# A change to a kernel

A Trainium2 kernel in raw Bass. Each change is traced through the code before it is run; then its result is given, and at the end why.

## The inputs

From the reference program:

~~~python
kernel_name = 'mk_prb_d1_jaxref_r8_3d8673'
~~~

The reference program's inputs, by name, type and shape:

~~~text
L0_attn_x: float32 [2, 1024, 256]
L0_attn_qkv_w: float32 [16, 48]
L0_attn_conv_w0: float32 [8, 1, 3, 3]
L0_attn_conv_b0: float32 [8]
L0_attn_conv_w1: float32 [8, 1, 3, 3]
L0_attn_conv_b1: float32 [8]
L0_attn_proj_w: float32 [16, 16]
L0_attn_proj_b: float32 [16]
L0_attn_ln_w: float32 [16]
L0_attn_ln_b: float32 [16]
L0_ffn_gate_weight: float32 [16, 256]
L0_ffn_e_score_correction_bias: float32 [16]
L0_ffn_gate_proj: float32 [16, 176, 256]
L0_ffn_up_proj: float32 [16, 176, 256]
L0_ffn_down_proj: float32 [16, 256, 176]
L0_ffn_shared_gate_w: float32 [352, 256]
L0_ffn_shared_up_w: float32 [352, 256]
L0_ffn_shared_down_w: float32 [256, 352]
~~~

## The kernel

This version passes the check below. Parts that the changes do not touch are left out, as marked.

~~~python
from contextlib import ExitStack
import concourse.bass as bass
from concourse import mybir
F32 = mybir.dt.float32
F32R = mybir.dt.float32r
I32 = mybir.dt.int32
ALU = mybir.AluOpType
ACT = mybir.ActivationFunctionType
AX = mybir.AxisListType
P = 128
B = 2
ROWS = 1024
H = 256
KT = H // P
T = B * ROWS
C = 16
TOK = H // C
WIN = 8
HD = C // 2
NE = 16
TOP = 6
I = 176
# ... lines 23 to 25 left out
BT = T // NBLK
# ... lines 27 to 33 left out
NT = T * TOP // P + NE - 1
RT = NT + 1
# ... lines 36 to 44 left out
WINDOW_OPS = (41, 41, 41, 41)
AHEAD = 16
SENT_BY = 32
MARKS = (5, 9, 12, 14, 15, 16)
PARTS = 7
READY = {0: MARKS[0] * TOP, MARKS[0] * TOP - NE + 1: MARKS[1] * TOP, MARKS[1] * TOP - NE + 1: TOK * TOP}
DONE = {first: min(mark * TOP + NE - 1, NT) for first, mark in zip((0,) + MARKS[1:], MARKS[1:])}
C_QKV, C_PROJ, C_GATE = 0, 3 * C, 4 * C
C_ROW = C_GATE + KT * NE
R_BIAS, R_LNW, R_LNB, R_PB, R_CW, R_CB = 0, NE, NE + C, NE + 2 * C, NE + 3 * C, NE + 3 * C + 6 * HD
# ... lines 55 to 79 left out
FETCHES = tuple((first, last, k) for first, last in GROUPS for k in range(TOP))
# ... lines 81 to 88 left out
def fetched(n):
    return sum(last - first for first, last, _ in (FETCHES[m] for m in range(n + 1) if place_of(m) == place_of(n)))
# ... lines 91 to 112 left out
def build(nc, x, wall, wexp, consts, out):
    ctx = ExitStack()
    with ctx:
# ... lines 116 to 124 left out
        def sem(name):
            return ctx.enter_context(nc.semaphore(name))
        xn_dram = nc.dram_tensor("xn_dram", [T, H], F32).ap()
        xs_dram = nc.dram_tensor("xs_dram", [NT * P, XW], F32).ap()
        y_dram = nc.dram_tensor("y_dram", [NT * P, H], F32).ap()
# ... lines 130 to 183 left out
        wrec_at = cursor[0]
        wrec = at("wrec", [P, NE * REC])
        after_w, cursor[0] = cursor[0], wrec_at + TAIL * REC * 4
        sil_at = cursor[0]
        sil = at("sil", [P, 2, BT])
        in_lo = at("in_lo", [P, 2, BT], F32R, sil_at)
        tri = at("tri", [P, P], F32R)
        all1 = at("all1", [P, P], F32R)
        selm = at("selm", [P, (TOK + len(MARKS)) * NE], F32R)
        ediag = at("ediag", [P, P], F32R)
        whole = at("whole", [P, (len(MARKS) + 1) * NE], I32)
        assert cursor[0] <= after_w, cursor[0] - after_w
        cursor[0] = after_w
        assert cursor[0] <= 229344, cursor[0]
        guA = [ctx.enter_context(nc.psum_tensor(f"gate{i}", [P, BT], F32)) for i in range(2)]
        guB = [ctx.enter_context(nc.psum_tensor(f"up{i}", [P, BT], F32)) for i in range(2)]
        ps_y = ctx.enter_context(nc.psum_tensor("ps_y", [P, TILES * H], F32))
        misc = [ctx.enter_context(nc.psum_tensor(f"misc{i}", [P, 512], F32)) for i in range(2)]
        x_in = [sem(f"x_in{i}") for i in range(len(XCHUNKS))]
        cst_in, xn_out = sem("cst_in"), sem("xn_out")
        first_zeros, more_zeros = sem("first_zeros"), sem("more_zeros")
        xn_in, out_sp, out_act, w_in, tail_in = sem("xn_in"), sem("out_sp"), sem("out_act"), sem("w_in"), sem("tail_in")
        raw_in = [sem(f"raw_in{i}") for i in range(SHARED)]
        sent = [sem(f"sent{i}") for i in range(LANES)]
        xg_in = [sem(f"xg_in{i}") for i in range(RING)]
        put = [sem(f"put{i}") for i in range(YRING)]
        got = [sem(f"got{i}") for i in range(PLACES)]
        added = sem("added")
        masks, zeros, gen, stat = sem("masks"), sem("zeros"), sem("gen"), sem("stat")
        rstd_ok, shift_ok, xn_ok = sem("rstd_ok"), sem("shift_ok"), sem("xn_ok")
        proj_ok, gw_ok, blk_ok, tp, hi_ok, lo_ok = sem("proj_ok"), sem("gw_ok"), sem("blk_ok"), sem("tp"), sem("hi_ok"), sem("lo_ok")
        logit_ps, sig_in, sig_ok = sem("logit_ps"), sem("sig_in"), sem("sig_ok")
        qkv_ps, qkv_ok, qkv_odd = sem("qkv_ps"), sem("qkv_ok"), sem("qkv_odd")
        tables, tri_ok, sel_ok, prefix_ps, ediag_ok, erow_ps, rows_ok = (
            sem("tables"), sem("tri_ok"), sem("sel_ok"), sem("prefix_ps"), sem("ediag_ok"), sem("erow_ps"), sem("rows_ok"))
        slots_ok, weights_ok, norm_ok = sem("slots_ok"), sem("weights_ok"), sem("norm_ok")
        wsplit_hi, wsplit_lo = sem("wsplit_hi"), sem("wsplit_lo")
# ... lines 221 to 229 stand in the diff
        row = cst[:, C_ROW:CONSTS]
        begins = sc[:, 0:5 * (PARTS + 1) * NE].rearrange("p (n e) -> p n e", n=5)
        seg = sc[:, HD * P - TOK * NE:]
        xw = xrow[:, :].rearrange("p (c w) -> p c w", w=XW)
        attT = qkv[:, 0:4096].rearrange("p (m h r) -> p m h r", h=2, m=16)
        Z = qkv[:, 4096:8192]
        xn2 = qkv[:, 8192:12288]
        SC, VAL, PAIR, GS, GR, BEAT, EIGHT, SUM, ONE, TWO = 0, 256, 512, 896, 960, 1024, 1280, 1408, 1536, 1792
        MORE, SAME, COUNT = 512, 768, 1024
        prodf = prod[:, :, :].rearrange("p a b -> p (a b)")
        def area(a, n):
            return prodf[:, a:a + n]
        def ce(a):
            return area(a, 256).rearrange("p (c e) -> p c e", e=NE)
        def lane_runs():
            return [(slice(32 * a + b, 32 * a + 32, 2), b, slice(a, 64, 4)) for a in range(4) for b in range(B)]
        def by_lane(table, b, r):
            return table[ROWS * b:ROWS * (b + 1), :].rearrange("(c r) w -> r c w", c=C)[r]
        places = [gat[:, i, :] for i in range(FEW - 1)] + [spare[:, :], sc[:, 0:WIDE * H]] + [prod[:, i, H:H + WIDE * H] for i in range(2)]
        def bank(n):
            return (misc[1][:, :], ps_y[:, 0:2 * H], ps_y[:, 2 * H:4 * H])[n % 3]
        def job_bank(n):
            if FIRST_JOBS <= n < EARLY_JOBS:
                return misc[1][:, :]
            if n < FIRST_JOBS:
                return (misc[1][:, :], ps_y[:, 0:2 * H], ps_y[:, 2 * H:4 * H])[n]
            return (misc[1][:, :], misc[0][:, :], ps_y[:, 0:2 * H], ps_y[:, 2 * H:4 * H])[n % 4]
        def qkv_home(bt, i, jh, br):
            c0 = (bt * 2 + br) * COMBO
            home = qkv[:, c0:c0 + COMBO].rearrange("p (t d k) -> p t d k", t=3, d=HD)
# ... lines 260 to 265 stand in the diff
                    engine.wait_ge(lane, 16 * len(range(i, n, LANES)))
        def zero_tiles(engine, t0, t1, done):
            engine.dma_start(xs_dram[t0 * P:t1 * P, :].rearrange("(t p) w -> p t w", p=P),
                             zrow[:, :].unsqueeze(1).to_broadcast([P, t1 - t0, XW])).then_inc(done, 16)
        def zeros_left(engine):
            engine.wait_ge(first_zeros, 16)
            engine.wait_ge(more_zeros, 16 * ((NT - DONE[0]) // ZT))
        def load_x(engine, n, b_of):
            c0, c1 = XCHUNKS[n]
            for run, b, r in lane_runs():
                if b == b_of:
                    engine.dma_start(yacc[run, c0 * H:c1 * H].rearrange("p (c w) -> p c w", w=H),
                                     x[b].rearrange("(c r) w -> r c w", c=C)[r, c0:c1, :]).then_inc(x_in[n], 16)
        def store_out(engine, i, b, done):
            c0, c1 = OUT_CHUNKS[i]
            engine.wait_ge(norm_ok, (c1 - 1) // TILES + 1)
            engine.wait_ge(added, TOP * sum(first < c1 for first, _ in GROUPS))
            for run, b_of, r in lane_runs():
                if b_of == b:
                    engine.dma_start(out[b].rearrange("(c r) w -> r c w", c=C)[r, c0:c1, :],
                                     yacc[run, c0 * H:c1 * H].rearrange("p (c w) -> p c w", w=H)).then_inc(done, 16)
        block = ctx.enter_context(nc.Block())
        @block.sync
        def _(sp):
            for n in range(len(XCHUNKS)):
                load_x(sp, n, 0)
                if n == 0:
                    sp.dma_start(raw[:, 0, :], wall[0]).then_inc(raw_in[0], 16)
                if n == 1:
                    sp.dma_start(cst[:, :], consts).then_inc(cst_in, 16)
            for m in (1, 2):
                sp.dma_start(raw[:, m, :], wall[m]).then_inc(raw_in[m], 16)
            sp.wait_ge(zeros, 1)
            zero_tiles(sp, 0, DONE[0], first_zeros)
            for e in range(TAIL):
                sp.dma_start(wrec[:, e * REC:(e + 1) * REC], wexp[:, e * REC:(e + 1) * REC]).then_inc(w_in, 16)
            for n, t in enumerate(range(DONE[0], NT, ZT)):
                sp.wait_ge(m_ok, ZEROS_AT + n * (UNITS - ZEROS_AT) // ((NT - DONE[0]) // ZT))
                zero_tiles(sp, t, t + ZT, more_zeros)
            sp.wait_ge(d_ok, UNITS)
            sp.wait_ge(erow_ps, 1)
            sp.wait_ge(rows_ok, 2)
            sp.wait_ge(weights_ok, 1)
            sp.wait_ge(m_ok, UNITS)
            sp.dma_start(wrec[:, TAIL * REC:], wexp[:, TAIL * REC:]).then_inc(tail_in, 16)
            sp.wait_ge(qkv_ps, QKV_JOBS - WIN)
            def load_tile(t):
                if t in READY:
                    landed(sp, sent, READY[t])
                if t >= RING:
                    sp.wait_ge(mid_ok, t - RING + 1)
                sp.dma_start(xg[:, t % RING, :], xs_dram[t * P:(t + 1) * P, :]).then_inc(xg_in[t % RING], 16)
            def store_tile(t):
                sp.wait_ge(y_sb, t + 1)
# ... lines 320 to 330 stand in the diff
                if XN_AT <= t < XN_AT + 2 * 4:
                    sp.wait_ge(attx_ok, 16)
                    sp.wait_ge(xn_out, 16 * 8)
                    run, b, r = lane_runs()[t - XN_AT]
                    sp.dma_start(xn2[run, :], xn_dram[ROWS * b:ROWS * (b + 1), :].rearrange("(k m) w -> k (m w)", m=TOK)[r]
                                 ).then_inc(xn_in, 16)
            for i in range(len(OUT_CHUNKS)):
                store_out(sp, i, 0, out_sp)
            sp.wait_ge(out_sp, 16 * 4 * len(OUT_CHUNKS))
            for i in range(YRING):
                sp.wait_ge(put[i], 16 * len(range(i, NT, YRING)))
        @block.gpsimd
        def _(pool):
            nc.gpsimd.memset(ident[:, :], 0.0).then_inc(gen, 1)
            nc.gpsimd.memset(mask8[:, :], 1.0).then_inc(gen, 1)
            nc.gpsimd.memset(expo[:, :], -0.5).then_inc(gen, 1)
            nc.gpsimd.memset(zrow[:, :], 0.0).then_inc(zeros, 1)
            pool.wait_ge(gen, 3)
            nc.gpsimd.affine_select(out=ident[:, :], in_=ident[:, :], compare_op=ALU.not_equal, fill=1.0, base=0,
                                    pattern=[[-1, P]], channel_multiplier=1).then_inc(masks, 1)
            nc.gpsimd.affine_select(out=mask8[:, :], in_=mask8[:, :], compare_op=ALU.is_ge, fill=0.0, base=0,
                                    pattern=[[-C, WIN]], channel_multiplier=1).then_inc(gen, 1)
            pool.wait_ge(gen, 4)
            nc.gpsimd.affine_select(out=mask8[:, :], in_=mask8[:, :], compare_op=ALU.is_ge, fill=0.0, base=C - 1,
                                    pattern=[[C, WIN]], channel_multiplier=-1).then_inc(masks, 1)
            def power(q):
                c0, c1 = XCHUNKS[q]
                pool.wait_ge(stat, q + 1)
                nc.gpsimd.tensor_tensor(rstd[:, c0:c1], mv[:, c0:c1, 1], expo[:, 0:c1 - c0], ALU.pow).then_inc(rstd_ok, 1)
                pool.wait_ge(rstd_ok, q + 1)
                nc.gpsimd.tensor_tensor(mv[:, c0:c1, 0], mv[:, c0:c1, 0], rstd[:, c0:c1], ALU.mult).then_inc(shift_ok, 1)
            def split_lo(m):
                pool.wait_ge(wsplit_hi, m + 1)
                nc.gpsimd.tensor_tensor(w_lo[:, m, :], raw[:, m, :], w_hi[:, m, :].bitcast(F32), ALU.subtract
                                        ).then_inc(wsplit_lo, 1)
            def split_hi(m):
                pool.wait_ge(raw_in[m], 16)
# ... lines 368 to 391 left out
            for n in range(TOK * TOP):
# ... lines 393 to 395 left out
                if n == MARKS[1] * TOP:
                    pool.wait_ge(more_zeros, 16 * ((NT - DONE[0]) // ZT))
# ... lines 398 to 400 left out
                if (n - PACED) * 3 // 5 > 0:
                    pool.wait_ge(mid_ok, (n - PACED) * 3 // 5)
# ... lines 403 to 409 left out
            for n, (first, last, k) in enumerate(FETCHES):
# ... lines 411 to 416 left out
                for c in range(first, last):
# ... lines 418 to 422 left out
        def _(act):
# ... lines 424 to 435 left out
            def qkv_store(n):
# ... lines 437 to 439 left out
                for br in range(2):
                    last = nc.scalar.activation(qkv_home(bt, i, jh, br), src[:, br], ACT.Copy)
                last.then_inc(qkv_ok, 1)
# ... lines 443 to 451 left out
                if u >= 2:
                    act.wait_ge(d_ok, u - 1)
                act.wait_ge(m_ok, u + 1)
                nc.scalar.activation(in_hi[:, u % 2, :], sil[:, u % 2, :], ACT.Copy).then_inc(ihi_ok, 1)
            load_x(act, 0, 1)
            act.wait_ge(zeros, 1)
            nc.scalar.activation(idle[:, :], zrow[:, 0:1], ACT.Copy)
            for n in range(1, len(XCHUNKS)):
                load_x(act, n, 1)
            norm(0)
            norm(1)
            high(0)
            split_hi(0)
            for n in range(2, VISITS):
                norm(n)
                high(n - 1)
            high(VISITS - 1)
            act.wait_ge(sig_in, 1)
            nc.scalar.activation(area(SC, 256), area(SC, 256), ACT.Sigmoid).then_inc(sig_ok, 1)
            for u in range(UNITS):
                first, second, last = late_jobs(u - 2)
                for n in first:
                    qkv_store(n)
                if u >= UNITS - 2:
                    hi(u - 1)
                silu(u)
                if 0 < u < UNITS - 2:
                    hi(u - 1)
                for n in range(FIRST_JOBS) if u == 1 else second + last:
                    qkv_store(n)
            hi(UNITS - 1)
            act.wait_ge(d_ok, UNITS)
            zeros_left(act)
            act.wait_ge(rows_ok, 2)
            for n in range(EARLY_JOBS, QKV_JOBS):
                if not on_vector(n):
                    qkv_store(n)
# ... lines 489 to 510 stand in the diff
                    act.wait_ge(qkv_ps, QKV_JOBS)
                nc.scalar.activation(y_s[:, t % YRING, :], ps_y[:, t % 2 * 2 * H:t % 2 * 2 * H + H], ACT.Copy).then_inc(y_sb, 1)
            def late_step(t):
                for b, piece in ATTX_AT.get(t, ()):
                    bt, br = divmod(b, 2)
                    if (b, piece) == (0, 0):
                        act.wait_ge(xn_out, 16 * 8)
                        landed(act, sent, TOK * TOP)
                    act.wait_ge(att_ok, b + 1)
                    src = qkv[:, b * COMBO:b * COMBO + HD * P]
                    dst = xrow[:, bt * 2048:(bt + 1) * 2048].rearrange("p (i j r d) -> p r d i j", i=WIN, j=16, r=2)[:, br]
                    if br == 0:
                        src = src.rearrange("p (d i j) -> p d i j", d=HD, i=WIN)
                    else:
                        src = src.rearrange("p (d j i) -> p d i j", d=HD, i=WIN)
                    some = slice(2 * piece, 2 * piece + 2)
                    nc.scalar.activation(dst[:, some], src[:, some], ACT.Copy).then_inc(attx_ok, 1)
                for j in TRANSPOSES_AT.get(t, ()):
                    bt, i = divmod(j, WIN)
                    act.wait_ge(at_ps, j + 1)
                    for l in range(2):
                        src = misc[j % 2][:, 0:2 * P].rearrange("p (h c a l) -> p l h c a", h=2, a=4, l=2)[:, l]
                        dst = qkv[:, 0:4096].rearrange("p (v a h l e c b) -> p v e b l h c a", v=4, a=4, h=2, l=2, e=2, b=B
                                                       )[:, i % 4, i // 4, bt, l]
                        last_copy = nc.scalar.activation(dst, src, ACT.Identity, bias=row[:, R_CB:R_CB + 1])
                    last_copy.then_inc(at_sb, 1)
                if t == NORM_AT:
                    act.wait_ge(var_ok, 1)
                    nc.scalar.activation(prod[:, 0, 0:2 * P], mx[:, :, :].rearrange("p h t -> p (h t)"), ACT.Sqrt).then_inc(dev_ok, 1)
                for j in PROJECTIONS_AT.get(t, ()):
                    act.wait_ge(z_ps, j + 1)
                    nc.scalar.activation(xrow[:, j * 512:(j + 1) * 512], misc[j % 2][:, :], ACT.Square).then_inc(sq_ok, 1)
            act.wait_ge(qkv_ps, QKV_JOBS - WIN)
# ... lines 544 to 550 stand in the diff
                    middle(t - 2)
# ... lines 552 to 559 stand in the diff
            for i in range(len(OUT_CHUNKS)):
                store_out(act, i, 1, out_act)
            act.wait_ge(out_act, 16 * 4 * len(OUT_CHUNKS))
        @block.tensor
        def _(pe):
            pe.wait_ge(masks, 1)
            for _ in range(WARM_UP):
                nc.tensor.matmul(guA[0][:, 0:P], ident[:, :], ident[:, :], start=True, stop=True)
            def transposes(n):
                if n >= 3:
                    pe.wait_ge(lo_ok, n - 2)
                pe.wait_ge(xn_ok, 2 * n + 2)
                for i in range(2):
                    for k in range(KT):
                        o = (i * KT + k) * P
                        last = nc.tensor.transpose(bank(n)[:, o:o + P], xw[:, 2 * n + i, k * P:(k + 1) * P], ident[:, :])
                last.then_inc(tp, 1)
            def gate_logits(n):
                pe.wait_ge(lo_ok, n + 1)
                pe.wait_ge(gw_ok, 1)
                for c in (2 * n, 2 * n + 1):
                    for q, (xs, k) in enumerate((xs, k) for xs in (xT_hi, xT_lo) for k in range(KT)):
                        last = nc.tensor.matmul(misc[0][:, c * 2 * NE:(c + 1) * 2 * NE], xs[:, k, c * P:(c + 1) * P], gw[:, k, :],
                                                start=(q == 0), stop=(q == 3))
                last.then_inc(logit_ps, 1)
            def qkv_job(n):
                bt, i, jh = job(n)
                if n == 0:
                    pe.wait_ge(blk_ok, 1)
                    pe.wait_ge(lo_ok, VISITS)
                if n < FIRST_JOBS:
                    before = -1
                elif n < EARLY_JOBS:
                    before = n - 1 if n > FIRST_JOBS else 0
                else:
                    before = n - 4 if n >= EARLY_JOBS + 4 else EARLY_JOBS - 1
                if n == EARLY_JOBS + 1:
                    pe.wait_ge(rows_ok, 2)
# ... lines 598 to 604 left out
                for q, (xs, ws) in enumerate(((xT_hi, blk_hi), (xT_lo, blk_hi), (xT_hi, blk_lo))):
                    last = nc.tensor.matmul(job_bank(n)[:, 0:3 * C * WIN], xs[:, jh, 2 * i + bt:T:16], ws[:, :], start=(q == 0), stop=(q == 2))
                last.then_inc(qkv_ps, 1)
            def prefix():
# ... lines 609 to 617 left out
                for s in range(1, TOK):
                    last = nc.tensor.matmul(misc[0][:, s * NE:wide], all1[:, :], selm[:, 0:wide - s * NE], start=False,
                                            stop=(s == TOK - 1), skip_group_check=True)
                last.then_inc(prefix_ps, 1)
# ... lines 622 to 625 left out
            def gate_up(u, between):
# ... lines 627 to 631 left out
                for a, (ps, done) in enumerate(((guA[u % 2], g_ps), (guB[u % 2], u_ps))):
                    for k in range(KT):
                        w0 = (a * KT + k) * P
                        for q, (ws, xs) in enumerate(((w_hi, xT_hi), (w_hi, xT_lo), (w_lo, xT_hi))):
                            last = nc.tensor.matmul(ps[:, :], ws[:, tile, w0:w0 + P], xs[:, k, b * BT:(b + 1) * BT],
                                                    start=(k == 0 and q == 0), stop=(k == KT - 1 and q == 2))
                    last.then_inc(done, 1)
                    for n in late_jobs(between)[a]:
                        qkv_job(n)
            def down(u):
                tile, b = u % SHARED, u // SHARED
                first, final = tile == 0, tile == SHARED - 1
                if first and b:
                    pe.wait_ge(y_ok, b)
                if u == 0:
                    pe.wait_ge(lo_ok, VISITS)
                    pe.wait_ge(qkv_ok, FIRST_JOBS)
                if u < LO_POOL:
                    pe.wait_ge(ilo_ok, u + 1)
                else:
                    pe.wait_ge(ilo_dve, u + 1 - LO_POOL)
                for t in range(TILES):
                    for q, (xs, ws) in enumerate(((in_hi, w_hi), (in_hi, w_lo), (in_lo, w_hi))):
                        last = nc.tensor.matmul(ps_y[:, t * H:(t + 1) * H], xs[:, u % 2, t * P:(t + 1) * P],
                                                ws[:, tile, UP:WTILE], start=(first and q == 0 and t % 2 == 0),
                                                stop=(final and q == 2), skip_group_check=True)
                last.then_inc(d_ok, 1)
            for n in range(VISITS):
                transposes(n)
                if n >= 2:
                    gate_logits(n - 2)
            gate_logits(VISITS - 2)
            gate_logits(VISITS - 1)
            gate_up(0, -1)
            gate_up(1, -1)
            for n in range(FIRST_JOBS):
                qkv_job(n)
            prefix()
            for s in range(UNITS):
                if s + 2 < UNITS:
                    gate_up(s + 2, s)
                down(s)
                for n in late_jobs(s)[2]:
                    qkv_job(n)
                if s == ROWS_AT:
                    expert_rows()
            def columns(t):
                pe.wait_ge(xg_in[t % RING], 16 * (t // RING + 1))
                if t >= 2:
# ... lines 681 to 687 stand in the diff
                    pe.wait_ge(mid_ok, t - 1)
# ... lines 689 to 712 stand in the diff
                if j >= 2:
                    pe.wait_ge(at_sb, j - 1)
                for h in range(2):
                    a0 = bt * 2048 + i * 256 + h * P
                    last = nc.tensor.transpose(misc[j % 2][:, h * P:(h + 1) * P], xrow[:, a0:a0 + P], ident[:, :])
                last.then_inc(at_ps, 1)
            def project(j):
                if j == 0:
                    pe.wait_ge(proj_ok, 1)
                    pe.wait_ge(at_sb, 16)
                if j >= 2:
                    pe.wait_ge(z_sb, j - 1)
                nc.tensor.matmul(misc[j % 2][:, :], ones[:, :], prow[:, :].unsqueeze(1).to_broadcast([2, 4, P]),
                                 start=True, stop=False, skip_group_check=True)
                for c in range(4):
                    last = nc.tensor.matmul(misc[j % 2][:, c * P:(c + 1) * P], attT[:, 2 * j + c // 2, c % 2], pblk[:, :],
                                            start=False, stop=True, skip_group_check=True)
                last.then_inc(z_ps, 1)
            pe.wait_ge(rows_ok, 2)
            sets = [[pe.alloc_register(f"w_of{s}_{i}") for i in range(4)] for s in range(2)]
            held = {}
# ... lines 734 to 757 stand in the diff
                    project(j)
        @block.vector
        def _(dve):
            mine = Tally()
            def do(ins):
                ins.then_inc(step, 1)
                mine.add()
            def settle(but=0):
                dve.wait_ge(step, mine.value() - but)
            def tt(o, a, b, op, but=0):
                settle(but)
                do(nc.vector.tensor_tensor(o, a, b, op))
            def norms(q):
                c0, c1 = XCHUNKS[q]
                dve.wait_ge(x_in[q], 16 * 8)
                for j in range(c0, c1):
                    do(nc.vector.bn_stats(stats[:, j, :], yacc[:, j * H:(j + 1) * H]))
                settle()
                for j in range(c0, c1):
                    do(nc.vector.bn_aggr(mv[:, j, :], stats[:, j, :]))
                settle()
                do(nc.vector.tensor_scalar(mv[:, c0:c1, 0], mv[:, c0:c1, 0], -1.0, None, ALU.mult))
                nc.vector.tensor_scalar_add(mv[:, c0:c1, 1], mv[:, c0:c1, 1], LN_EPS).then_inc(stat, 1)
            def low(n):
                dve.wait_ge(hi_ok, n + 1)
                wide = slice(2 * n * P, (2 * n + 2) * P)
                nc.vector.tensor_tensor(xT_lo[:, :, wide].rearrange("p k (c l) -> p c k l", c=2),
                                        bank(n).rearrange("p (c k l) -> p c k l", c=2, k=KT),
                                        xT_hi[:, :, wide].bitcast(F32).rearrange("p k (c l) -> p c k l", c=2), ALU.subtract
                                        ).then_inc(lo_ok, 1)
            def gate_weights():
                dve.wait_ge(cst_in, 16)
                gate = cst[:, C_GATE:C_GATE + KT * NE].rearrange("p (k e) -> p k e", k=KT)
                do(nc.vector.tensor_copy(gw[:, :, 0:NE], gate))
                settle()
                nc.vector.tensor_tensor(gw[:, :, NE:2 * NE], gate, gw[:, :, 0:NE].bitcast(F32), ALU.subtract).then_inc(gw_ok, 1)
            def qkv_weights():
# ... lines 795 to 860 left out
            def routing():
# ... lines 862 to 933 left out
                later = slice(2 * NE, (PARTS + 1) * NE)
                tt(work[:, later], shift[:, later], shift[:, NE:PARTS * NE], ALU.subtract)
# ... lines 936 to 939 left out
                do(nc.vector.tensor_scalar(work[:, later], work[:, later], float(P), None, ALU.mult))
# ... lines 941 to 1006 left out
            def y_sum(b):
                dve.wait_ge(d_ok, SHARED * (b + 1))
                for j in range(TILES):
                    c = TILES * b + j
                    acc = yacc[:, c * H:(c + 1) * H]
                    last = nc.vector.scalar_tensor_tensor(acc, ps_y[:, j * H:(j + 1) * H], row[:, R_LNB + c:R_LNB + c + 1], acc,
                                                          ALU.add, ALU.add)
                    if j + 1 < TILES:
                        do(last)
                last.then_inc(y_ok, 1)
# ... lines 1017 to 1024 left out
            def qkv_store(n):
# ... lines 1026 to 1028 left out
                for br in range(2):
                    last = nc.vector.tensor_copy(qkv_home(bt, i, jh, br), src[:, br])
                last.then_inc(qkv_odd, 1)
            def keys(ap, d):
                return ap.rearrange("p (d w k) -> p d k w", d=HD, k=WIN)[:, d]
            def attention():
                kwq = "p (k w q) -> p k w q"
                for b in range(2 * B):
# ... lines 1037 to 1071 left out
                    taps = row[:, R_CW:R_CW + 6 * HD].rearrange("p (r t d) -> p r t d", r=2, t=3)[:, br]
                    v3, q3, p3 = (a.rearrange("p (d w t) -> p d w t", d=HD, t=WIN) for a in (vv, q, prod[:, 0, :]))
                    v2, q2, p2 = (a.rearrange("p d w t -> p d (w t)") for a in (v3, q3, p3))
                    tt(q2, v2, taps[:, 1].unsqueeze(2).to_broadcast([P, HD, P]), ALU.mult)
                    yield
                    for t, (o, i) in ((0, (slice(1, 8), slice(0, 7))), (2, (slice(0, 7), slice(1, 8)))):
                        tt(p2, v2, taps[:, t].unsqueeze(2).to_broadcast([P, HD, P]), ALU.mult)
                        yield
                        tt(q3[:, :, :, o], q3[:, :, :, o], p3[:, :, :, i], ALU.add)
                        yield
                    dve.wait_ge(exp_ok, b + 1)
                    settle()
                    do(nc.vector.tensor_reduce(rs, st, AX.X, ALU.add))
                    yield
                    settle()
                    do(nc.vector.reciprocal(rs, rs))
                    yield
                    tt(sk, sk, rs.unsqueeze(1).to_broadcast([P, WIN, P]), ALU.mult)
                    yield
                    def value(n, but):
                        pk = sk[:, n].rearrange("p (w q) -> p w q", q=WIN)
                        vk = vv.rearrange("p (d w k) -> p k d w", d=HD, k=WIN)[:, n]
                        tt(prod[:, n % 2, :].rearrange("p (d w q) -> p d w q", d=HD, q=WIN),
                           pk.unsqueeze(1).to_broadcast([P, HD, 16, WIN]), vk.unsqueeze(3).to_broadcast([P, HD, 16, WIN]),
                           ALU.mult, but)
                    for n in range(0, WIN, 2):
                        value(n, 1 if n else 0)
                        yield
                        value(n + 1, 1)
                        yield
                        tt(q, q, prod[:, 0, :], ALU.add, 1)
                        yield
                        settle()
                        if n + 2 < WIN:
                            do(nc.vector.tensor_tensor(q, q, prod[:, 1, :], ALU.add))
                        else:
                            nc.vector.tensor_tensor(q, q, prod[:, 1, :], ALU.add).then_inc(att_ok, 1)
                        yield
# ... lines 1110 to 1132 stand in the diff
            Zt = Z.rearrange("p (t c) -> p t c", c=C)
            var = mx[:, :, :].rearrange("p h t -> p (h t)")
            dev, newton = prod[:, 0, 0:2 * P], prod[:, 1, 0:2 * P]
            def projected(j):
                dve.wait_ge(sq_ok, j + 1)
                nc.vector.tensor_tensor(Zt[:, 32 * j:32 * j + 32, :], misc[j % 2][:, :].rearrange("p (t c) -> p t c", c=C),
                                        row[:, R_LNW:R_LNW + C].unsqueeze(1).to_broadcast([P, 32, C]), ALU.mult).then_inc(z_sb, 1)
                do(nc.vector.tensor_reduce(var[:, 32 * j:32 * j + 32],
                                           xrow[:, j * 512:(j + 1) * 512].rearrange("p (t c) -> p t c", c=C), AX.X, ALU.add))
            def normalise():
                settle()
                nc.vector.tensor_scalar(var, var, 1.0 / C, LN_EPS, ALU.mult, ALU.add).then_inc(var_ok, 1)
                yield
                dve.wait_ge(dev_ok, 1)
                do(nc.vector.reciprocal(dev, dev))
                yield
                tt(newton, dev, dev, ALU.mult)
                tt(newton, newton, var, ALU.mult)
                yield
                settle()
                do(nc.vector.tensor_scalar(newton, newton, -0.5, 1.5, ALU.mult, ALU.add))
                tt(dev, dev, newton, ALU.mult)
                yield
                dve.wait_ge(z_sb, 8)
                dve.wait_ge(xn_in, 16 * 8)
                xt = xn2.rearrange("p (t c) -> p t c", c=C)
                for b in range(NBLK):
                    some = slice(TILES * b, TILES * b + TILES)
                    part = Zt[:, :, some]
                    acc = yacc[:, b * 1024:(b + 1) * 1024].rearrange("p (c t) -> p c t", c=TILES)
                    tt(part, part, dev.unsqueeze(2).to_broadcast([P, 2 * P, TILES]), ALU.mult)
                    yield
                    tt(part, part, xt[:, :, some], ALU.add)
                    yield
                    settle()
                    dve.wait_ge(added, sums.value())
                    nc.vector.tensor_tensor(acc, acc, part.rearrange("p t c -> p c t"), ALU.add).then_inc(norm_ok, 1)
# ... lines 1170 to 1172 left out
            def add_results(n):
                first, last, _ = FETCHES[n]
                acc = yacc[:, first * H:last * H]
# ... lines 1176 to 1178 left out
                if parts.value():
                    dve.wait_ge(norm_ok, parts.value())
                nc.vector.tensor_tensor(acc, acc, places[place_of(n)][:, 0:(last - first) * H], ALU.add).then_inc(added, 1)
                sums.add()
            route = routing()
            heads = attention()
            for u in range(-1, UNITS):
                if u >= 0:
                    mult(u)
                for _ in range(ROUTE_PLAN.get(u, 0)):
                    next(route, None)
                if u >= LO_POOL:
                    lo(u)
                if u % SHARED == 0 and u > 0:
                    y_sum(u // SHARED - 1)
                if u == ROWS_AT + 2:
                    assert next(route, None) is None
                    tile_experts()
                for _ in range(HEADS_PLAN.get(u, 0)):
                    next(heads)
            y_sum(NBLK - 1)
            zeros_left(dve)
            for i in range(EARLY_JOBS // 4):
                qkv_store(EARLY_JOBS + 4 * i + 3)
                next(heads)
            assert AHEAD == sum(HEADS_PLAN.values()) + EARLY_JOBS // 4
            dve.wait_ge(qkv_ps, QKV_JOBS)
            projection_weights()
            late = normalise()
            sets = [[dve.alloc_register(f"weight_of{s}_{i}") for i in range(4)] for s in range(2)]
            dve.wait_ge(rows_ok, 2)
            for t in range(NT):
                if t % 4 == 0:
                    group = sets[t // 4 % 2]
                    nc.vector.load(group, e_row[0:1, t:t + 4])
                    held = [nc.vector.snap(r, min_val=H, max_val=H + NE - 1) for r in group]
                if t - 1 in EXP_AT and t >= 2:
# ... lines 1216 to 1223 stand in the diff
                for j in PROJECTIONS_AT.get(t - 1, ()):
                    projected(j)
                for n in ADD_AT.get(t, ()):
                    add_results(n)
                if t >= NORM_AT:
                    next(late)
            assert next(heads, None) is None
            for i, _ in enumerate(late):
                if i % 2:
                    add_results(sums.value())
            for n in range(sums.value(), len(FETCHES)):
                add_results(n)
EXP_AT = {next(t for t in range(1, NT) if quota_until(t - 1) >= sum(WINDOW_OPS[:b]) + 17 - AHEAD): b for b in range(2 * B)}
def kernel(**inputs):
    import numpy as np
    import concourse.bacc as bacc
    from concourse.bass_utils import run_bass_kernel_spmd as run
    a = {k: np.asarray(v) for k, v in inputs.items()}
    def tiles_up(w):
        w = np.concatenate([w, np.zeros((-len(w) % P, H), w.dtype)])
        return w.reshape(-1, P, KT, P).transpose(0, 3, 2, 1)
    def tiles_down(w):
        w = np.concatenate([w, np.zeros((-len(w) % P, H), w.dtype)])
        return w.reshape(-1, P, H)
    g = tiles_up(a["L0_ffn_shared_gate_w"])
    u = tiles_up(a["L0_ffn_shared_up_w"])
    d = tiles_down(a["L0_ffn_shared_down_w"].T)
    wall = np.ascontiguousarray(np.concatenate([g.reshape(SHARED, P, KT * P), u.reshape(SHARED, P, KT * P), d], axis=2))
    both = np.concatenate([a["L0_ffn_gate_proj"], a["L0_ffn_up_proj"]], axis=1)
    both = both.reshape(NE, 2 * I, KT, P).transpose(3, 0, 2, 1).reshape(P, NE, KT * 2 * I)
    low = a["L0_ffn_down_proj"].reshape(NE, H, 2, HALF).transpose(3, 0, 2, 1).reshape(HALF, NE, 2 * H)
    low = np.concatenate([low, np.zeros((P - HALF, NE, 2 * H), low.dtype)])
    wexp = np.ascontiguousarray(np.concatenate([both, low], axis=2).reshape(P, NE * REC))
    taps = np.stack([a["L0_attn_conv_w0"][:, 0, 1, :].T, a["L0_attn_conv_w1"][:, 0, :, 1].T])
    vec = np.concatenate([a["L0_ffn_e_score_correction_bias"], a["L0_attn_ln_w"], a["L0_attn_ln_b"], a["L0_attn_proj_b"],
                          taps.reshape(-1)])
    bias = np.tile(np.concatenate([a["L0_attn_conv_b0"], a["L0_attn_conv_b1"]]), WIN)[:, None]
# ... lines 1261 to 1271 left out
~~~

## The check

Each version is built for the chip and then run in the instruction-level simulator with its race detector on. The run must end, and the outputs must be finite and agree with the reference within bounds. A version can fail by a data race, a semaphore race, a deadlock, NaN or inf, wrong values, a read of memory that it has not written, or a refusal by the build. The simulator fills memory that was never written with NaN and refuses most reads of bytes that still belong to an earlier tile. The race detector takes semaphore waits and drains, with what follows from them, as order. Queue order serves between TensorE's matmuls and transposes, except in the row-tile case below; on another engine it does not order a compute instruction's write after an earlier compute instruction's read, whatever the distance. It also counts as data races, when nothing orders them, two engines on one PSUM bank and 32-partition quadrant, reads included; two matmuls from different row tiles of one tiling mode into one bank and quadrant; and two Pool instructions in which different Q7 cores both read or both write the same 16 partitions, the cores being counted from each operand's start partition. A wait on an engine's compute instruction covers its earlier compute instructions. Most reads of SBUF or PSUM bytes last written under another tensor's name are refused, padding included.

## Change 1, to the kernel above

~~~diff
--- before.py
+++ after.py
@@ -221,9 +221,8 @@
         g_ps, u_ps, sil_ok, m_ok, ihi_ok, ilo_ok, ilo_dve = (
             sem("g_ps"), sem("u_ps"), sem("sil_ok"), sem("m_ok"), sem("ihi_ok"), sem("ilo_ok"), sem("ilo_dve"))
         d_ok, y_ok = sem("d_ok"), sem("y_ok")
-        xt_ps, xt_sb, gu_ps, gate_ok, mid_ok, it_ps, it_sb, yt_ps, y_sb = (
-            sem("xt_ps"), sem("xt_sb"), sem("gu_ps"), sem("gate_ok"), sem("mid_ok"), sem("it_ps"), sem("it_sb"),
-            sem("yt_ps"), sem("y_sb"))
+        round_ps, xt_sb, gate_ok, mid_ok, it_sb, y_sb = (
+            sem("round_ps"), sem("xt_sb"), sem("gate_ok"), sem("mid_ok"), sem("it_sb"), sem("y_sb"))
         step, sub_ok, exp_ok, att_ok, attx_ok = sem("step"), sem("sub_ok"), sem("exp_ok"), sem("att_ok"), sem("attx_ok")
         at_ps, at_sb, z_ps, z_sb, sq_ok = sem("at_ps"), sem("at_sb"), sem("z_ps"), sem("z_sb"), sem("sq_ok")
         var_ok, dev_ok = sem("var_ok"), sem("dev_ok")
@@ -260,6 +259,8 @@
             if br == 0:
                 return home[:, :, :, i * 16 + jh * 8:i * 16 + jh * 8 + 8]
             return home.rearrange("p t d (j i) -> p i t d j", i=WIN)[:, i, :, :, jh * 8:jh * 8 + 8]
+        def rounds(t, later):
+            return t + later + 3
         def landed(engine, lanes, n):
             for i, lane in enumerate(lanes):
                 if len(range(i, n, LANES)):
@@ -320,11 +321,11 @@
                 sp.dma_start(y_dram[t * P:(t + 1) * P, :], y_s[:, t % YRING, :]).then_inc(put[t % YRING], 16)
             for t in range(LEAD):
                 load_tile(t)
-            for t in range(NT + 3):
+            for t in range(NT + 4):
                 if t + LEAD < NT:
                     load_tile(t + LEAD)
-                if t >= 3:
-                    store_tile(t - 3)
+                if t >= 4:
+                    store_tile(t - 4)
                 if t - XN_OUT_AT in range(2 * 4):
                     run, b, r = lane_runs()[t - XN_OUT_AT]
                     sp.dma_start(by_lane(xn_dram, b, r), xw[run, :, 0:H]).then_inc(xn_out, 16)
@@ -489,22 +490,24 @@
             def columns(t):
                 if t - 3 in EXP_AT:
                     act.wait_ge(xt_sb, t)
-                act.wait_ge(xt_ps, t + 1)
+                act.wait_ge(round_ps, rounds(t, -2))
                 nc.scalar.activation(xgT[:, t % 2, :], guB[t % 2][:, 0:H], ACT.Copy).then_inc(xt_sb, 1)
             def gate(t):
-                act.wait_ge(gu_ps, t + 1)
+                act.wait_ge(round_ps, rounds(t, 0))
                 if t >= 2:
                     act.wait_ge(mid_ok, t - 1)
                 nc.scalar.activation(gate_s[:, t % 2, :], guA[t % 2][:, 0:I], ACT.Silu).then_inc(gate_ok, 1)
             def middle(t):
                 if t in EXP_AT:
                     act.wait_ge(it_sb, t)
-                act.wait_ge(it_ps, t + 1)
+                act.wait_ge(round_ps, rounds(t, 2))
                 nc.scalar.activation(interT[:, t % 2, :], ps_y[0:HALF, t % 2 * 2 * H + H:(t % 2 + 1) * 2 * H], ACT.Copy).then_inc(it_sb, 1)
             def result(t):
-                if t + 2 in EXP_AT and t:
-                    act.wait_ge(y_sb, t)
-                act.wait_ge(yt_ps, t + 1)
+                if t + 3 in EXP_AT:
+                    act.wait_ge(it_sb, t + 3)
+                    if t:
+                        act.wait_ge(y_sb, t)
+                act.wait_ge(round_ps, rounds(t, 4))
                 if t >= YRING:
                     act.wait_ge(put[t % YRING], 16 * (t // YRING))
                 elif t == 0:
@@ -544,7 +547,7 @@
             act.wait_ge(d_ok, UNITS)
             columns(0)
             columns(1)
-            for t in range(NT + 3):
+            for t in range(NT + 4):
                 if t < NT:
                     gate(t)
                 if 2 <= t < NT + 2 and t - 1 not in EXP_AT:
@@ -552,8 +555,8 @@
                 if t in EXP_AT:
                     exponentials(EXP_AT[t])
                 else:
-                    if t >= 3:
-                        result(t - 3)
+                    if t >= 4:
+                        result(t - 4)
                     if t + 2 < NT:
                         columns(t + 2)
                 late_step(t)
@@ -681,7 +684,7 @@
                     pe.wait_ge(xt_sb, t - 1)
                 for k in range(KT):
                     last = nc.tensor.transpose(guB[t % 2][:, k * P:(k + 1) * P], xg[:, t % RING, k * P:(k + 1) * P], ident[:, :])
-                last.then_inc(xt_ps, 1)
+                return last
             def gate_up_tile(t, record):
                 pe.wait_ge(xt_sb, t + 1)
                 if t >= 2:
@@ -689,24 +692,26 @@
                 for k in range(KT):
                     last = nc.tensor.matmul(guA[t % 2][:, 0:2 * I], xgT[:, t % 2, k * P:(k + 1) * P],
                                             wrec[:, bass.ds(record + k * 2 * I, 2 * I)], start=(k == 0), stop=(k == KT - 1))
-                last.then_inc(gu_ps, 1)
+                return last
             def middle(t):
                 pe.wait_ge(mid_ok, t + 1)
                 if t >= 2:
-                    pe.wait_ge(y_sb, t - 1)
+                    pe.wait_ge(it_sb, t - 1)
                 elif t == 0:
                     pe.wait_ge(qkv_ok, QKV_JOBS - EARLY_JOBS // 4)
                     pe.wait_ge(qkv_odd, EARLY_JOBS // 4)
                 for k in range(2):
                     o = t % 2 * 2 * H + H + k * P
                     last = nc.tensor.transpose(ps_y[0:HALF, o:o + P], inter_s[:, t % 2, k * HALF:(k + 1) * HALF], ident[:, :])
-                last.then_inc(it_ps, 1)
+                return last
             def down_tile(t, record):
                 pe.wait_ge(it_sb, t + 1)
+                if t >= 2:
+                    pe.wait_ge(y_sb, t - 1)
                 for k in range(2):
                     last = nc.tensor.matmul(ps_y[:, t % 2 * 2 * H:t % 2 * 2 * H + H], interT[:, t % 2, k * P:(k + 1) * P],
                                             wrec[0:HALF, bass.ds(record + KT * 2 * I + k * H, H)], start=(k == 0), stop=(k == 1))
-                last.then_inc(yt_ps, 1)
+                return last
             def transpose_attention(j):
                 bt, i = divmod(j, WIN)
                 pe.wait_ge(attx_ok, 8 * bt + 8)
@@ -734,24 +739,26 @@
             pe.wait_ge(m_ok, UNITS)
             for n in range(EARLY_JOBS, QKV_JOBS):
                 qkv_job(n)
-            columns(0)
-            columns(1)
+            columns(0).then_inc(round_ps, 1)
+            columns(1).then_inc(round_ps, 1)
             pe.wait_ge(w_in, 16 * TAIL)
             pe.wait_ge(tail_in, 16)
-            for t in range(NT + 3):
+            for t in range(NT + 4):
                 if t < NT:
                     if t % 4 == 0:
                         group = sets[t // 4 % 2]
                         nc.tensor.load(group, w_row[0:1, t:t + 4])
                         for i in range(4):
                             held[t + i] = nc.tensor.snap(group[i], min_val=0, max_val=(NE - 1) * REC)
-                    gate_up_tile(t, held[t])
+                if t + 2 < NT:
+                    last = columns(t + 2)
+                if t >= 4:
+                    last = down_tile(t - 4, held[t - 4])
                 if 2 <= t <= NT + 1:
-                    middle(t - 2)
-                if t >= 3:
-                    down_tile(t - 3, held[t - 3])
-                if t + 2 < NT:
-                    columns(t + 2)
+                    last = middle(t - 2)
+                if t < NT:
+                    last = gate_up_tile(t, held[t])
+                last.then_inc(round_ps, 1)
                 for j in TRANSPOSES_AT.get(t, ()):
                     transpose_attention(j)
                 for j in PROJECTIONS_AT.get(t, ()):
@@ -1110,23 +1117,22 @@
                     dve.wait_ge(att_ok, b + 1)
             def middle(t, weight):
                 dve.wait_ge(gate_ok, t + 1)
-                if t >= 2:
-                    dve.wait_ge(it_ps, t - 1)
                 nc.vector.scalar_tensor_tensor(inter_s[:, t % 2, :], guA[t % 2][:, I:2 * I], xg[:, t % RING, bass.ds(weight, 1)],
                                                gate_s[:, t % 2, :], ALU.mult, ALU.mult).then_inc(mid_ok, 1)
             def tile_columns(t):
                 dve.wait_ge(xt_sb, t)
-                dve.wait_ge(xt_ps, t + 1)
+                dve.wait_ge(round_ps, rounds(t, -2))
                 nc.vector.tensor_copy(xgT[:, t % 2, :], guB[t % 2][:, 0:H]).then_inc(xt_sb, 1)
             def tile_middle(t):
                 if t:
                     dve.wait_ge(it_sb, t)
-                dve.wait_ge(it_ps, t + 1)
+                dve.wait_ge(round_ps, rounds(t, 2))
                 nc.vector.tensor_copy(interT[:, t % 2, :], ps_y[0:HALF, t % 2 * 2 * H + H:(t % 2 + 1) * 2 * H]).then_inc(it_sb, 1)
             def tile_result(t):
                 if t:
                     dve.wait_ge(y_sb, t)
-                dve.wait_ge(yt_ps, t + 1)
+                dve.wait_ge(round_ps, rounds(t, 4))
+                dve.wait_ge(it_sb, t + 3)
                 if t >= YRING:
                     dve.wait_ge(put[t % YRING], 16 * (t // YRING))
                 nc.vector.tensor_copy(y_s[:, t % YRING, :], ps_y[:, t % 2 * 2 * H:t % 2 * 2 * H + H]).then_inc(y_sb, 1)
@@ -1216,8 +1222,8 @@
                     tile_middle(t - 2)
                 middle(t, held[t % 4])
                 if t in EXP_AT:
-                    if t >= 3:
-                        tile_result(t - 3)
+                    if t >= 4:
+                        tile_result(t - 4)
                     tile_columns(t + 2)
                 for _ in range(attention_quota(t)):
                     next(heads)
~~~

### Trace

1. The hunks, in order.
- Semaphores: `xt_ps, gu_ps, it_ps, yt_ps` become one `round_ps`.
- `rounds(t, later)` returns `t + later + 3`.
- SP: loop to `NT + 4`, stores tile `t - 4`.
- ACT: `columns`, `gate`, `middle`, `result` wait on `round_ps`; `result` gets `it_sb, t + 3` when `t + 3 in EXP_AT`; loop to `NT + 4`, `result(t - 4)`.
- PE bodies return `last`; `middle` waits `it_sb, t - 1` instead of `y_sb`; `down_tile` gains `y_sb, t - 1`.
- PE loop: columns(t+2), down(t-4), middle(t-2), gate_up(t), then one increment.
- DVE: `middle` loses its `it_ps` wait; `tile_*` wait on `round_ps`; `tile_result` also waits `it_sb, t + 3`; result index `t - 4`.

2. Counts. columns(0) and columns(1) give 1 and 2; round t ends at t+3. columns(t) runs in round t-2, which ends at t+1 = `rounds(t, -2)`; for t = 0 and 1 that is 1 and 2. gate_up(t) gives t+3, middle(t) in round t+2 gives t+5, down(t) in round t+4 gives t+7. All agree with `later` = 0, 2, 4. NT = 2048*6/128 + 15 = 111. Rounds 111 and 112 have down and middle, 113 and 114 only down, so `last` is fresh in every round. down(110) is in round 114, the last one; result(110) waits for 117, which is its increment.

3. Does the single increment cover the earlier work of the round? It sits on the round's last TensorE instruction. The Trainium skill's tensor page says matmuls start and complete in program order, so the count covers all four parts. Only PE increments `round_ps`, so no semaphore race arises there.

4. PSUM bank of `ps_y`. Tile t uses the 512 columns from `t % 2 * 2 * H`, one 2 KiB bank: result in 0:256, transposed middle in 256:512. Round t writes down(t-4) and middle(t-2), both to bank t%2. The readers are middle(t-2) and result(t-4), after count t+3. The next writer is round t+2: down(t-2) waits `it_sb` t-1, so middle(t-2) was copied, and `y_sb` t-3, so result(t-4) was copied. PE middle(t) follows it in the queue and waits `it_sb` t-1 itself. First trips: round 2 middle(0), after the QKV waits; round 4 down(0) waits `it_sb` 1, no result existing yet. Round 114: down(110) waits `it_sb` 111 and `y_sb` 109, so result(108) is read. No PE write meets a reader.

5. Can `start=True` of down spoil the transposes' half? The skill says the flag clears bits, not data, and the down group of two matmuls is finished before the transposes begin. Nothing accumulates afterwards.

6. Now ACT and DVE reading one bank together. Both reads open at the same count, and the PSUM page counts read against read as a collision. In an ordinary round both are ACT's. In round r with r-1 in EXP_AT, DVE does tile_middle(r-2) and ACT result(r-4): with t = r-4, t+3 is in EXP_AT, and ACT waits `it_sb` r-1, which is middle(r-2). In round r in EXP_AT, ACT does middle(r-2) and DVE tile_result(r-4), which waits `it_sb` (r-4)+3 = r-1. Both pairings are serialised. The older result(r-6) of the bank was complete before PE's down(r-4) could start, by its `y_sb` wait.

7. Are the increments of `y_sb`, `it_sb` and `xt_sb` ordered across engines? tile_result(t) waits `y_sb` t. The ACT result after it, with index t+1, has (t+1)+3 in EXP_AT and waits `y_sb` t+1. `if t:` omits only tile 0, which has no predecessor. ACT middle(t) with t in EXP_AT waits `it_sb` t, and tile_middle waits likewise. columns(t) with t-3 in EXP_AT waits `xt_sb` t. An EXP round of 1 gives tile_columns(3), tile_middle(0) in round 2, ACT middle(1) waiting `it_sb` 1: consistent.

8. SBUF reuse where a wait vanished. `inter_s[t % 2]`: DVE middle(t) overwrites what PE middle(t-2) reads in round t. DVE waits `gate_ok` t+1, and ACT gate(t) waited `round_ps` t+3, the end of round t. Ordered. `xgT[t % 2]`: the copy for t+2 waits count t+3, behind gate_up(t). `interT[t % 2]`: the copy for t waits t+5, and down(t-2) lies in round t+2. `gate_s` keeps its `mid_ok` wait.

9. `guA` and `guB`. gate_up(t) waits `mid_ok` t-1, after both ACT's and DVE's reads of tile t-2. columns(t+2) keeps the wait `xt_sb` t+1, so guB[t%2] was read. Moving columns ahead of gate_up removes neither wait.

10. Registers held longer. Two sets of four serve tiles 0-3, 4-7, and so on. At t = 8 the load fills set 0 again; down(0..3) ran in rounds 4..7, and down(4) uses set 1. At t = 12 set 1 is refilled; down(7) ran in round 11. It fits, and each value was taken with `snap`. At t = 108 the slice ends at 112 = RT, and after NT no load occurs.

11. Is there a cycle? PE round t needs `xt_sb` t+1, `it_sb` t-3, `y_sb` t-5 and `mid_ok` t-1. These are ACT's and DVE's work of round t-2, each opened by count t+1, the end of PE round t-2. In an EXP round DVE's tile_result needs ACT middle(t-2), issued before `exponentials`. In the following round ACT's result(t-3) needs DVE's tile_middle(t-1), which DVE issues before its middle(t+1). ACT gate(t+1) does not need it: PE round t+1 needs only `it_sb` t-2. No cycle.

12. SP. Iteration t stores tile t-4, whose result needs PE round t; before, tile t-3 also needed round t. The new dependency is that round t begins with columns(t+2), so tile t+2 must be loaded before the store; loads through t+LEAD are already issued. LEAD, RING and YRING are left out, and so is PACED. The last store is tile 110 at t = 114.

13. Results reach `y_dram` one round later. The adds of ADD_AT wait on fetches that wait on `put`. With DVE standing in round t after middle(t), PE can reach round t+2, so results up to t-2 can complete, against t-1 before. DONE[0] = min(30 + 15, 111) = 45, so tile 44 must be stored. ADD_AT and the fetch waits are left out, so the slack is not visible. A tight ADD_AT would turn this into a deadlock.

14. Weighing. Every printed hazard closes. The riskiest new access is the pair of reads of one `ps_y` bank from ACT and DVE, closed by `act.wait_ge(it_sb, t + 3)` and `dve.wait_ge(it_sb, t + 3)`; the dropped `it_ps` wait is closed by `gate_ok` through `round_ps`. What remains is the unseen slack of ADD_AT and the load lead. The forecast is a pass, with a deadlock as the likeliest alternative.

Verdict before the run: it passes the check (chance of passing: 83 in 100).

### Result

The version passed the check. It also gave the right result on a Trainium2 chip.

## Why change 1 passed

A near version failed with a data race:

~~~text
PsumBankConflict: PSUM bank conflict (core 0): DVE READ(ps_y) and the earlier Activation READ(ps_y) both use PSUM bank 5, partitions 0-31, and nothing orders them: the earlier instruction is Activation instruction #216 and engine DVE is only synchronized with Activation instructions through #215.
Prior Instruction I-1978 : ACT Activation wait:S[round_ps]>=28 out=[dt.float32@interT_86_set+256:[[512, 88], [1, 256]]] in=[dt.float32@ps_y_set+768:[[1024, 88], [1, 256]], 0, 1, 0] func=ActivationFunctionType.Copy  update:S[it_sb]++1
[cut]
~~~

From that version to this one:

~~~diff
--- before.py
+++ after.py
@@ -504,6 +504,8 @@
                 nc.scalar.activation(interT[:, t % 2, :], ps_y[0:HALF, t % 2 * 2 * H + H:(t % 2 + 1) * 2 * H], ACT.Copy).then_inc(it_sb, 1)
             def result(t):
-                if t + 3 in EXP_AT and t:
-                    act.wait_ge(y_sb, t)
+                if t + 3 in EXP_AT:
+                    act.wait_ge(it_sb, t + 3)
+                    if t:
+                        act.wait_ge(y_sb, t)
                 act.wait_ge(round_ps, rounds(t, 4))
                 if t >= YRING:
@@ -1131,4 +1133,5 @@
                     dve.wait_ge(y_sb, t)
                 dve.wait_ge(round_ps, rounds(t, 4))
+                dve.wait_ge(it_sb, t + 3)
                 if t >= YRING:
                     dve.wait_ge(put[t % YRING], 16 * (t // YRING))
~~~

The skill's PSUM page and the message both treat two engines reading one bank and quadrant, unordered, as a conflict. Here result and middle halves share a bank: `ps_y` columns from `t % 2 * 2 * H`. One `round_ps` count opens both reads: `rounds(t, 4)` for tile t equals `rounds(t + 2, 2)`. When one engine makes both reads there is no pair. Around an `EXP_AT` round they split.

The near version shows it. Its ACT instruction I-1978 waits `round_ps` >= 28, increments `it_sb` and reads `ps_y_set+768`. Since 23 + 5 = 28 and 512 + 256 = 768, this is ACT `middle(23)`. The DVE side is not printed. It is likely `tile_result(21)`, as 21 + 7 = 28 and tile 21 uses the same bank. ACT was covered only through #215.

The added `dve.wait_ge(it_sb, t + 3)` makes that wait 24, the increment of `middle(23)`. The mirror case, DVE `tile_middle(t + 2)` beside ACT `result(t)`, is held by `act.wait_ge(it_sb, t + 3)`; its failure alone is not run.

PE writes stay out through `it_sb` and `y_sb` in `down_tile`, and `it_sb` in PE's `middle`. The dropped `it_ps` wait on `inter_s` is replaced by `gate_ok`, behind `round_ps` t + 3.

The trace in hindsight. The forecast was right. Step 6 decided it: both splits between ACT and DVE, each closed by its `it_sb` wait; the near version's message confirms the danger.

Step 13 is false in "DONE[0] = min(30 + 15, 111) = 45" and "tile 44 must be stored". The code zips first 0 with `MARKS[1]` = 9, so `DONE[0]` = min(54 + 15, 111) = 69, and tile 68 is the last of those tiles. The reach of t-2 against t-1 in that step recounts correctly.

Steps 12 and 13 left `LEAD`, `RING`, `YRING`, `PACED` and `ADD_AT` open because their lines are left out. The pass settles that their slack is enough for this run. The remaining counts, including t + 3, t + 5 and t + 7 and the register refills at 8 and 12, recount correctly.

To carry over. When separate PSUM semaphores are merged into one count per round, list the reads that this count opens on one bank, find the rounds where different engines make them, and check that a wait orders each pair, reads against reads included.
